# A change to a kernel

A Trainium2 kernel in raw Bass. Each change is traced through the code before it is run; then its result is given, and at the end why.

## The inputs

The reference program's inputs, by name, type and shape:

~~~text
x: float32 [16, 112, 256]
ctx_1024: float32 [16, 375, 256]
fside_BxSxS2_0: float32 [16, 112, 375]
mask_BxSxS2_ik1: int32 [16, 112, 375]
g_xattn: float32 [1]
g_ffn: float32 [1]
L0_xattn_wq_k: float32 [256, 256]
L0_xattn_wq_b: float32 [256]
L0_xattn_wk_k: float32 [256, 256]
L0_xattn_wk_b: float32 [256]
L0_xattn_wv_k: float32 [256, 256]
L0_xattn_wv_b: float32 [256]
L0_xattn_wo_k: float32 [256, 256]
L0_xattn_wo_b: float32 [256]
L0_ffn_norm_weight: float32 [256]
L0_ffn_router_w: float32 [8, 256]
L0_ffn_sw1: float32 [256, 1024]
L0_ffn_sb1: float32 [1024]
L0_ffn_sw2: float32 [1024, 256]
L0_ffn_sb2: float32 [256]
L0_ffn_ew1: float32 [8, 256, 1024]
L0_ffn_eb1: float32 [8, 1024]
L0_ffn_ew2: float32 [8, 1024, 256]
L0_ffn_eb2: float32 [8, 256]
~~~

## The kernel

This version passes the check below. Parts that the changes do not touch are left out, as marked.

~~~python
from contextlib import ExitStack
import concourse.bass as bass
from concourse import mybir
F32, F16, I32 = mybir.dt.float32, mybir.dt.float16, mybir.dt.int32
ALU = mybir.AluOpType
ACT = mybir.ActivationFunctionType
AX = mybir.AxisListType
P = 128
B, S, D = 16, 112, 256
S2, H = 375, 16
DH = D // H
T = B * S
NT = T // P
NTP = 8
KC = 3
KP = S2 // KC
ND = D // P
E, F = 8, 1024
NF = F // P
TILE = 256
ST = T // TILE
RT = (2 * T + E * (TILE - 1)) // TILE
ZT = -(-(RT + 2) // (B - 2))
ROWS = ZT * (B - 2) * TILE
assert ROWS >= (RT + 2) * TILE
RW = 2 * D + 4
YPAD = 4
YROWS = YPAD + 2 * T
SMALLS = 9
PROBS = 8
PREP = 4
BIAS_TILES = 2
LEAD = 3
ZEROS = B - 2
QB = 4
QC = B // QB
Q_TILES = [range(-(-c * QB * S // P), -(-(c + 1) * QB * S // P)) for c in range(QC)]
W_ORDER = (1, 0, 2, 3)
HI, LO = 0, 1
PASSES = ((HI, HI), (HI, LO), (LO, HI))
ORDER = [h + d for h in range(0, H, 4) for d in (0, 2, 1, 3)]
SLOT = 64
STACK = 3 * DH
Q_PARTS, K_PARTS = (HI, LO, HI), (HI, HI, LO)
BACK = 2
LN_EPS, RMS_EPS = 1e-5, 1e-8
BIG = 3.0e38
def flamingo_block(nc, x, ctx, gp, mask, g_xattn, g_ffn, wq, bq, wk, bk, wv, bv, wo, bo, nw, router,
# ... lines 49 to 51 left out
    k_scratch = nc.dram_tensor("k_scratch", (B, H, STACK, S2), F16, kind="Internal").ap()
    q_scratch = nc.dram_tensor("q_scratch", (H, STACK, T), F16, kind="Internal").ap()
    x_sent = nc.dram_tensor("x_sent", (ROWS, RW), F16, kind="Internal").ap()
    y_back = nc.dram_tensor("y_back", (YROWS, D), F32, kind="Internal").ap()
    with ExitStack() as st:
        def sb(name, shape, dt):
            return st.enter_context(nc.sbuf_tensor(name, shape, dt))
        def sem(name):
            return st.enter_context(nc.semaphore(name))
# ... lines 61 to 118 left out
        before = sb("before", [P, 2, NTP + NT, E], F32)
# ... lines 120 to 134 left out
        PAD = 2 * DH
        values_pad = [w[0:KP, 1].rearrange("p a n c -> p (a n c)").bitcast(F32)[:, 0:KC * (H + 1) * PAD].rearrange(
            "p (c n) -> p c n", c=KC) for w in (w1, w2)]
        xn = w1[:, 0].rearrange("p a c f -> p (a c f)").bitcast(F32).rearrange("p (i d) -> p i d", d=D)
        NX = 2 * ND * F // 2 // D
        y_sb = sb("y_sb", [P, TILE // P, D], F32)
        zero = y_sb[:, :, :].rearrange("p a d -> p (a d)").bitcast(F16)
        ps = st.enter_context(nc.psum_tensor("ps", [P, 8, 512], F32))
        SC, PT, OB, PR = (0, 1), (2, 3), (4, 5), (6, 7)
        in_x, in_w = [sem(f"in_x{n}") for n in range(2)], [sem(f"in_wa{n}") for n in range(4)]
        in_small, in_bias = sem("in_small"), sem("in_bias")
        in_ctx = [sem(f"in_ctx{p}") for p in range(2)]
        in_mask = [sem(f"in_mask{p}") for p in range(2)]
        in_gp = [sem(f"in_gp{p}") for p in range(2)]
        consts = sem("consts")
        dve_step, act_step = sem("dve_step"), sem("act_step")
        dve_ask, act_ask, act_gave = sem("dve_ask"), sem("act_ask"), sem("act_gave")
        w_hi, w_lo = sem("w_hi"), sem("w_lo")
        small_T, small_out = sem("small_T"), sem("small_out")
        xn_made, xn_T, xn_hi, xn_lo = sem("xn_made"), sem("xn_T"), sem("xn_hi"), sem("xn_lo")
        q_mm, q_hi, q_lo, q_out = sem("q_mm"), sem("q_hi"), sem("q_lo"), sem("q_out")
        q_in = [sem(f"q_in{c}") for c in range(QC)]
        bo_made, resid = sem("bo_made"), sem("resid")
        neg_made, qb_made = sem("neg_made"), sem("qb_made")
        ctx_hi, ctx_lo = sem("ctx_hi"), sem("ctx_lo")
        prep_mm, prep_act, prep_lo = sem("prep_mm"), sem("prep_act"), sem("prep_lo")
        k_out = sem("k_out")
        k_in = [[sem(f"k_in{p}_{m}") for m in range(ND)] for p in range(2)]
        sc_made, sc_read, exp_made = sem("sc_made"), sem("sc_read"), sem("exp_made")
        pt_made, pt_read, av_made = sem("pt_made"), sem("pt_read"), sem("av_made")
        gp_times, pt_copied = sem("gp_times"), sem("pt_copied")
        o_read, rr_made, rT_mm, rT_made = sem("o_read"), sem("rr_made"), sem("rT_mm"), sem("rT_made")
        ri_made, oT_hi, oT_lo = sem("ri_made"), sem("oT_hi"), sem("oT_lo")
        pj_mm, x2_made = sem("pj_mm"), sem("x2_made")
        root_made, n2_made, n2_hi, n2_lo = sem("root_made"), sem("n2_made"), sem("n2_hi"), sem("n2_lo")
        n2_T, n2_Ts, rl_mm = sem("n2_T"), sem("n2_Ts"), sem("rl_mm")
        z_done = sem("z_done")
        gap_zero, pad_zero, sent_zero, sum_zero = sem("gap_zero"), sem("pad_zero"), sem("sent_zero"), sem("sum_zero")
        cnt_made, rank_mm, slot_made, tiles_made, scattered = (
            sem("cnt_made"), sem("rank_mm"), sem("slot_made"), sem("tiles_made"), sem("scattered"))
        in_w1, in_w2 = sem("in_w1"), sem("in_w2")
        in_b2 = sem("in_b2")
        w1_hi, w1_lo, w2_hi, w2_lo = sem("w1_hi"), sem("w1_lo"), sem("w2_hi"), sem("w2_lo")
        x_in = sem("x_in")
        xT_mm, xT_made = sem("xT_mm"), sem("xT_made")
        h_mm, h_relu, h_hi, h_split = sem("h_mm"), sem("h_relu"), sem("h_hi"), sem("h_split")
        y_mm, y_made, y_out, y_free = sem("y_mm"), sem("y_made"), sem("y_out"), sem("y_free")
        words_taken, word_made, dest_cmp = sem("words_taken"), sem("word_made"), sem("dest_cmp")
        back_in = [sem(f"back_in{n}") for n in range(NT // BACK)]
        mixed, out_done = sem("mixed"), sem("out_done")
        block = st.enter_context(nc.Block())
        SC_FREE, PROBS_FREE, PT_FREE, AT_FREE, O_FREE, Y_FREE = 2, PROBS, 2, 2, 2, 1
        def bank(n, rows, cols):
            return ps[0:rows, n, 0:cols]
        POOL_HEADS = (0, 4, 8, 12)
        NPOOL, NDVE = len(POOL_HEADS), H - len(POOL_HEADS)
        def by_pool(n):
            return sum(m <= n for m in POOL_HEADS)
        def by_dve(n):
            return n + 1 - by_pool(n)
        def turned_ctx(k):
            return ps[:, PR[k], 0:KC * P].bitcast(F16).rearrange("p (a c n) -> p a c n", a=2, c=KC)
        def turned_sums(p):
            return ps[:, OB[p], 256:256 + ND * S].rearrange("p (c q) -> p c q", c=ND)
        @block.sync
        def _(sp):
            half = NT // 2
            w_of = (wq, wk, wv, wo)
            def load_x(n):
                rows = slice(n * half * P, (n + 1) * half * P)
                sp.dma_start(x_sb[:, n * half:(n + 1) * half], x_rows[rows].rearrange("(i p) d -> p i d", p=P)).then_inc(in_x[n], 16)
            def load_attention_weights(n):
                sp.dma_start(wstage[:, n], w_of[n].rearrange("(c p) n -> p c n", p=P)).then_inc(in_w[n], 16)
            def load_context(b, p):
                sp.dma_start(ctx_in[:, p], ctx[bass.ds(b, 1)].rearrange("a (c p) d -> p (a c) d", p=KP)).then_inc(in_ctx[p], 16)
            def load_mask(b, p):
                sp.dma_start(mask_in[:, p], mask[bass.ds(b, 1)].rearrange("a q k -> q (a k)")).then_inc(in_mask[p], 16)
            def load_group_prob(b, p):
                sp.dma_start(gp_in[:, p], gp[bass.ds(b, 1)].rearrange("a q k -> q (a k)")).then_inc(in_gp[p], 16)
            load_x(0)
            load_context(0, 0)
            load_attention_weights(W_ORDER[0])
            load_x(1)
            for to, of in ((bcol_in[0:2, :], bq), (bcol_in[2:4, :], bk)):
                sp.dma_start(to, of.rearrange("(c p) -> c p", p=P)).then_inc(in_bias, 16)
            load_attention_weights(W_ORDER[1])
            load_mask(0, 0)
            load_group_prob(0, 0)
            load_attention_weights(W_ORDER[2])
            load_attention_weights(W_ORDER[3])
            smalls = [(bv_in[:, :], bv.rearrange("(a n) -> a n", a=1)),
                      (bo_bc[:, :], bo.partition_broadcast(P)),
                      (nw_bc[:, :], nw.partition_broadcast(P)),
                      (b1_in[0:E], eb1), (b1_in[E:E + 1], sb1.rearrange("(a n) -> a n", a=1)),
                      (r_in[:, :], router),
                      (gates[:, 0:1], g_xattn.partition_broadcast(P)),
                      (gates[:, 1:2], g_ffn.partition_broadcast(P)),
                      (sb2_bc[:, :], sb2.partition_broadcast(P))]
            for to, of in smalls:
                sp.dma_start(to, of).then_inc(in_small, 16)
            load_context(1, 1)
            load_mask(1, 1)
            load_group_prob(1, 1)
            def restack_keys(b, p):
                for m in range(ND):
                    high, low = sp.compute_val(7 * b + 3 + m), sp.compute_val(2 * b + 1 + m)
                    sp.wait_ge(in_x[0], 16)
                    sp.wait_ge(prep_act, high)
                    sp.wait_ge(prep_lo, low)
                    heads = k_scratch[bass.ds(b, 1), m * H // ND:(m + 1) * H // ND].rearrange("a h r k -> (a h) r k")
                    for n, c in enumerate(K_PARTS):
                        sp.dma_start(heads[:, n * DH:(n + 1) * DH], kT[:, c, m]).then_inc(k_out, 16)
                    sp.wait_ge(k_out, 96 * b + 48 * m + 48)
                    for par in range(2):
                        lo, pairs = par * SLOT, slice(m * H // 2 // ND, (m + 1) * H // 2 // ND)
                        sp.dma_start(kst[lo:lo + STACK, p, pairs], heads.rearrange("(j e) r k -> e r j k", e=2)[par]
                                     ).then_inc(k_in[p][m], 16)
            def load_weights(e):
                if e > 0:
                    sp.wait_ge(w1_lo, e + 1)
                sp.dma_start(w1s[:, :, :], ew1[e].rearrange("(c p) f -> p c f", p=P)).then_inc(in_w1, 16)
                if e > 0:
                    sp.wait_ge(w2_lo, e + 1)
                sp.dma_start(w2s[:, :, :], ew2[e].rearrange("(c p) d -> p c d", p=P)).then_inc(in_w2, 16)
            restack_keys(0, 0)
            sp.wait_ge(gap_zero, 1)
            def restack_queries(c):
                cols = slice(c * QB * S, (c + 1) * QB * S)
                sp.wait_ge(q_hi, ND * (c + 1))
                sp.wait_ge(q_lo, ND * (c + 1))
                for m in range(ND):
                    for n, a in enumerate(Q_PARTS):
                        sp.dma_start(q_scratch[m * H // ND:(m + 1) * H // ND, n * DH:(n + 1) * DH, cols], qT[:, a, m, cols]).then_inc(q_out, 16)
                sp.wait_ge(q_out, 96 * (c + 1))
                for par in range(2):
                    sp.dma_start(q_stack[par * SLOT:par * SLOT + STACK, :, cols],
                                 q_scratch[:, :, cols].rearrange("(j e) r t -> e r j t", e=2)[par]).then_inc(q_in[c], 16)
            restack_queries(0)
            sp.wait_ge(sent_zero, 1)
            def send_zeros(t):
                sp.dma_start(x_sent[bass.ds(t * ZT * TILE, ZT * TILE)].rearrange("(a p) c -> p a c", p=P),
                             zero[:, 0:RW].unsqueeze(1).to_broadcast([P, ZT * TILE // P, RW])).then_inc(z_done, 16)
            def next_sides(t, p):
                next_t = sp.compute_val(t + 1)
                sp.wait_ge(in_x[0], 16)
                sp.wait_ge(ctx_lo, next_t)
                sp.wait_ge(neg_made, next_t)
                load_context(t + 2, p)
                load_mask(t + 2, p)
            def step(t, p, more=True):
                if not (isinstance(t, int) and t == 0):
                    turned, used = sp.compute_val(7 * t), sp.compute_val(NPOOL * t)
                    sp.wait_ge(in_x[0], 16)
                    sp.wait_ge(prep_mm, turned)
                    sp.wait_ge(gp_times, used)
                    load_group_prob(t + 1, 1 - p)
                restack_keys(t + 1, 1 - p)
                if more:
                    next_sides(t + 1, 1 - p)
                if isinstance(t, int) and t + 1 < QC:
                    restack_queries(t + 1)
                if isinstance(t, int) and t + 1 == QC:
                    sp.wait_ge(small_T, 2)
                    sp.dma_start(w1s[:, :, :], sw1.rearrange("(c p) f -> p c f", p=P)).then_inc(in_w1, 16)
                    sp.wait_ge(w_lo, 4)
                    sp.dma_start(w2s[:, :, :], sw2.rearrange("(c p) d -> p c d", p=P)).then_inc(in_w2, 16)
                if more:
                    send_zeros(t)
            next_sides(0, 0)
            for t in range(QC + 1):
                step(t, t % 2)
            with sp.Fori(QC // 2, B // 2 - 2) as i:
                step(2 * i + 1, 1)
                step(2 * i + 2, 0)
            send_zeros(B - 3)
            step(B - 3, 1, False)
            step(B - 2, 0, False)
            sp.wait_ge(w1_lo, 1)
            sp.wait_ge(w2_lo, 1)
            load_weights(0)
            sp.wait_ge(av_made, H // 2 * B + AT_FREE)
            sp.dma_start(b2_bc, eb2.partition_broadcast(P)).then_inc(in_b2, 16)
            load_weights(1)
            sp.wait_ge(scattered, 16 * 2 * NT)
            sp.dma_start(xin[:, :, :], x_sent[0:TILE].rearrange("(a p) c -> p a c", p=P)).then_inc(x_in, 16)
            sp.wait_ge(tiles_made, 1)
            for e in range(2, E):
                load_weights(e)
            end = sp.value_load(tile_of[0:1, E:E + 1], min_val=E, max_val=RT)
            done = sp.compute_val(end + Y_FREE)
            sp.wait_ge(in_x[0], 16)
            sp.wait_ge(y_free, done)
            for n in range(NT // BACK):
                sp.dma_start(back[:, n * BACK:(n + 1) * BACK].rearrange("p i c d -> p i (c d)"),
                             y_back[YPAD + n * BACK * 2 * P:YPAD + (n + 1) * BACK * 2 * P].rearrange("(i p c) d -> p i (c d)", p=P, c=2)
                             ).then_inc(back_in[n], 16)
            for n in range(NT // BACK):
                sp.wait_ge(mixed, (n + 1) * BACK)
                rows, tiles = slice(n * BACK * P, (n + 1) * BACK * P), slice(n * BACK, (n + 1) * BACK)
                sp.dma_start(out_rows[rows].rearrange("(i p) d -> p i d", p=P), x_sb[:, tiles]).then_inc(out_done, 16)
            sp.wait_ge(out_done, 16 * NT // BACK)
        @block.gpsimd
        def _(pool):
            pool.memset(ident[:, :], 0.0).then_inc(consts, 1)
            pool.wait_ge(consts, 1)
            pool.affine_select(out=ident[:, :], in_=ident[:, :], compare_op=ALU.not_equal, fill=1.0,
                               base=0, pattern=[[-1, P]], channel_multiplier=1).then_inc(consts, 1)
            pool.wait_ge(consts, 2)
            pool.tensor_copy(ident16[:, :], ident[:, :]).then_inc(consts, 1)
            pool.memset(ones16[:, :], 1.0).then_inc(consts, 1)
            pool.wait_ge(consts, 4)
            pool.memset(arena[32:64, :], 0.0).then_inc(gap_zero, 1)
            pool.wait_ge(gap_zero, 1)
            def make_neg(b, p, n):
                loaded = pool.compute_val(16 * n)
                pool.wait_ge(consts, 4)
                pool.wait_ge(in_mask[p], loaded)
                pool.tensor_scalar(neg[:, p], mask_in[:, p], 1.0e9, -1.0e9, ALU.mult, ALU.add).then_inc(neg_made, 1)
            def take_queries(b, p, part):
                rows, pairs = slice(0, SLOT + STACK), slice(part * H // 4, (part + 1) * H // 4)
                pool.tensor_copy(qb[rows, p, pairs], q_stack[rows, pairs, bass.ds(b * S, S)]).then_inc(qb_made, 1)
            def context_high(b, p, n, turned, chunks):
                loaded = pool.compute_val(16 * n)
                pool.wait_ge(consts, 4)
                pool.wait_ge(in_ctx[p], loaded)
                if turned is not None:
                    pool.wait_ge(prep_mm, turned)
                pool.tensor_copy(ctx_pair[:, HI, chunks], ctx_in[:, p, chunks]).then_inc(ctx_hi, chunks.stop - chunks.start)
            def context_low(b, p):
                now = pool.compute_val(KC * b + KC)
                pool.wait_ge(consts, 4)
                pool.wait_ge(ctx_hi, now)
                pool.tensor_tensor(ctx_pair[:, LO], ctx_in[:, p], ctx_pair[:, HI], ALU.subtract).then_inc(ctx_lo, 1)
            context_high(0, 0, 1, None, slice(0, KC))
            context_low(0, 0)
            make_neg(0, 0, 1)
            for w in (w1, w2):
                pool.memset(w[:, 1].rearrange("p a n c -> p (a n c)").bitcast(F32), 0.0).then_inc(pad_zero, 1)
            context_high(1, 1, 1, ND, slice(0, KC))
            context_low(1, 1)
            pool.memset(zero, 0.0).then_inc(sent_zero, 1)
            pool.wait_ge(gap_zero, 1)
            pool.wait_ge(q_in[0], 32)
            for part in range(2):
                take_queries(0, 0, part)
            pool.memset(tri[:, :], 0.0).then_inc(consts, 1)
            pool.wait_ge(consts, 5)
            pool.affine_select(out=tri[:, :], in_=tri[:, :], compare_op=ALU.is_ge, fill=1.0,
                               base=0, pattern=[[-1, P]], channel_multiplier=1).then_inc(consts, 1)
            for e in range(E):
                pool.memset(order[:, e:e + 1], float(E - e)).then_inc(sum_zero, 1)
            pool.memset(before[:, :, :, :], 0.0).then_inc(sum_zero, 1)
            pool.memset(est[:, :, :], 0.0).then_inc(sum_zero, 1)
            pool.iota(token_row[:, :], [[2 * P, NT]], base=YPAD, channel_multiplier=2).then_inc(sum_zero, 1)
            pool.wait_ge(sum_zero, E + 3)
            def times_group_prob(t, n, p, loaded=None):
                now = pool.compute_val(H * t + n + 1)
                pool.wait_ge(consts, 4)
                if loaded is not None:
                    loaded = pool.compute_val(16 * loaded)
                    pool.wait_ge(in_gp[p], loaded)
                pool.wait_ge(exp_made, now)
                pool.tensor_tensor(probs[:, n % PROBS], probs[:, n % PROBS], gp_in[:, p], ALU.mult).then_inc(gp_times, 1)
            def step(t, p, own, ahead, more=True, last=False):
                for k, n in enumerate(POOL_HEADS):
                    times_group_prob(t, n, p, own if k == 0 else None)
                    if k == 0 and more:
                        turned = pool.compute_val(7 * t + 9)
                        context_high(t + 2, p, own + 1, turned, slice(0, 2))
                    if k == 1 and more:
                        context_high(t + 2, p, own + 1, turned, slice(2, KC))
                    if k == 1 and not last:
                        done = pool.compute_val(H * t + SC_FREE)
                        pool.wait_ge(consts, 4)
                        pool.wait_ge(sc_read, done)
                        make_neg(t + 1, 1 - p, ahead)
                    if k == 2 and more:
                        context_low(t + 2, p)
                    if not more:
                        first = (k + (len(POOL_HEADS) if last else 0)) * BIAS_TILES
                        if first < NT:
                            tiles = slice(first, min(first + BIAS_TILES, NT))
                            pool.tensor_tensor(x_sb[:, tiles], x_sb[:, tiles],
                                               bo_bc[:, :].unsqueeze(1).to_broadcast([P, tiles.stop - first, D]), ALU.add).then_inc(resid, 1)
                    if k in (2, 3) and not last:
                        take_queries(t + 1, 1 - p, k - 2)
            for t in range(QC + 1):
                if t == QB - 1:
                    pool.wait_ge(q_in[1], 32)
                step(t, t % 2, t // 2 + 1, (t + 1) // 2 + 1)
            for c in range(2, QC):
                pool.wait_ge(q_in[c], 32)
            with pool.Fori(QC // 2, B // 2 - 2) as i:
                step(2 * i + 1, 1, i + 1, i + 2)
                step(2 * i + 2, 0, i + 2, i + 2)
            step(B - 3, 1, B // 2 - 1, B // 2)
            pool.wait_ge(bo_made, 1)
            pool.wait_ge(xn_made, NT)
            step(B - 2, 0, B // 2, B // 2, more=False)
            step(B - 1, 1, B // 2, None, more=False, last=True)
            def split_low(n, p):
                pool.wait_ge(w1_hi, n + 1)
                pool.tensor_tensor(w1[:, p, LO], w1s[:, :, :], w1[:, p, HI], ALU.subtract).then_inc(w1_lo, 1)
                pool.wait_ge(w2_hi, n + 1)
                pool.tensor_tensor(w2[:, p, LO], w2s[:, :, :], w2[:, p, HI], ALU.subtract).then_inc(w2_lo, 1)
            split_low(0, 0)
            split_low(1, 1)
            pool.tensor_copy(xwords[:, :, 0], token_row[:, :]).then_inc(word_made, 1)
            pool.wait_ge(word_made, 2)
            pool.wait_ge(n2_lo, NT)
            pool.wait_ge(slot_made, 1)
            pool.wait_ge(z_done, 16 * ZEROS)
            for i in range(NT):
                for j in range(2):
                    pool.indirect_dma_start(x_sent[:, :], bass.IndirectOffsetOnAxis(ap=slots[:, j, i:i + 1], axis=0),
                                            xpair[:, i], None).then_inc(scattered, 16)
            pool.wait_ge(tiles_made, 1)
            for e in range(E):
                first = pool.value_load(tile_of[0:1, e:e + 1], min_val=e, max_val=RT)
                end = pool.value_load(tile_of[0:1, e + 1:e + 2], min_val=e + 1, max_val=RT)
                if e + 1 < E:
                    split_low(e + 2, e % 2)
                with pool.Fori(first, end) as r:
                    made, gone = pool.compute_val(2 * r + 2 * ST + 4), pool.compute_val(32 * r + 32)
                    pool.wait_ge(consts, 4)
                    pool.wait_ge(y_made, made)
                    for a in range(TILE // P):
                        pool.indirect_dma_start(y_back[:, :], bass.IndirectOffsetOnAxis(ap=dest[:, a:a + 1], axis=0),
                                                y_sb[:, a], None).then_inc(y_out, 16)
                    pool.wait_ge(consts, 4)
                    pool.wait_ge(y_out, gone)
                    pool.sem_inc(y_free, 1)
        @block.scalar
        def _(act):
            def weights_high(n):
                act.wait_ge(in_w[n], 16)
                act.activation(wpair[:, n, HI], wstage[:, n], ACT.Copy, scale=0.25 if n == 0 else 1.0).then_inc(w_hi, 1)
            def turned_high(tiles):
                for i in tiles:
                    act.wait_ge(xn_T, i + 1)
                    act.activation(xnT[:, HI, :, i * P:(i + 1) * P], bank(i % 4, P, D).rearrange("p (c t) -> p c t", c=ND),
                                   ACT.Copy).then_inc(xn_hi, 1)
            def queries_high(c):
                for m in range(ND):
                    act.wait_ge(q_mm, ND * c + m + 1)
                    act.activation(qT[:, HI, m, c * QB * S:(c + 1) * QB * S], bank(OB[m], P, QB * S), ACT.Identity,
                                   bias=bcol[:, m:m + 1]).then_inc(q_hi, 1)
            def prep_piece(b, k, p):
                act.wait_ge(prep_mm, 7 * b + k + 1)
                if k < 2:
                    act.activation(ctxT[:, :, k].rearrange("p a (c n) -> p a c n", c=KC), turned_ctx(k)[:, :, :, 0:KP],
                                   ACT.Copy).then_inc(prep_act, 1)
                elif k < 4:
                    if not (isinstance(b, int) and b == 0):
                        act.wait_ge(k_out, 96 * b)
                    act.activation(kT[:, HI, k - 2], bank(PR[k - 2], P, S2), ACT.Identity,
                                   bias=bcol[:, k:k + 1]).then_inc(prep_act, 1)
                elif k == 6:
                    act.activation(gpT[:, p], bank(PR[1], KP, KC * S).rearrange("p (c q) -> p c q", c=KC), ACT.Copy).then_inc(prep_act, 1)
                elif k == 4:
                    if isinstance(b, int) and b == 0:
                        act.wait_ge(pad_zero, 2)
                    act.activation(head_columns(p, 0, 2), bank(PR[1], KP, 2 * D).rearrange("p (c h d) -> p c h d", c=2, h=H),
                                   ACT.Copy).then_inc(prep_act, 1)
                else:
                    act.activation(head_columns(p, 2, 3), bank(PR[0], KP, D).rearrange("p (c h d) -> p c h d", c=1, h=H),
                                   ACT.Copy).then_inc(prep_act, 1)
            def head_columns(p, first, end):
                return values_pad[p][:, first:end, 0:H * PAD].rearrange("p c (h e) -> p c h e", h=H)[:, :, :, DH:PAD]
            def take_sums(t, p):
                act.wait_ge(rT_mm, t + 1)
                act.wait_ge(o_read, t + O_FREE)
                act.activation(rT[:, :, :], turned_sums(p), ACT.Copy).then_inc(rT_made, 1)
            def split_out(t):
                act.wait_ge(o_read, t + 1 + O_FREE)
                act.activation(oT[:, HI, :, bass.ds(t * S, S)], o32[:, :, :], ACT.Copy).then_inc(oT_hi, 1)
            weights_high(W_ORDER[0])
            act.wait_ge(small_T, 1)
            act.activation(bcol[:, 0:2], bank(PR[0], P, 4)[:, 0:2], ACT.Copy, scale=0.25).then_inc(small_out, 1)
            act.activation(bcol[:, 2:4], bank(PR[0], P, 4)[:, 2:4], ACT.Copy).then_inc(small_out, 1)
            weights_high(W_ORDER[1])
            act.wait_ge(dve_ask, 1)
            act.activation(nrm[:, 1], nrm[:, 0], ACT.Sqrt).then_inc(act_gave, 1)
            for k in range(4):
                prep_piece(0, k, 0)
            turned_high(Q_TILES[0])
            turned_high(Q_TILES[1])
            queries_high(0)
            weights_high(W_ORDER[2])
            weights_high(W_ORDER[3])
            act.wait_ge(in_small, 16 * SMALLS)
            act.activation(bv_pair[:, HI], bv_in[:, :], ACT.Copy).then_inc(w_hi, 1)
            for c in range(1, QC):
                if c + 1 < QC:
                    turned_high(Q_TILES[c + 1])
                queries_high(c)
            for k in range(4, 7):
                prep_piece(0, k, 0)
            act.wait_ge(small_T, 3)
            act.activation(b1[:, :, :], bank(PT[0], P, NF * (E + 1)).rearrange("p (f e) -> p f e", f=NF), ACT.Copy).then_inc(small_out, 1)
            act.activation(routerT[:, HI], bank(PT[1], P, ND * E).rearrange("p (c e) -> p c e", c=ND), ACT.Copy).then_inc(small_out, 1)
            act.activation(gates[:, :], gates[:, :], ACT.Tanh).then_inc(act_gave, 1)
            def copy_probs(t, n):
                act.wait_ge(pt_made, 16 * t + n + 1 + PROBS_FREE)
                act.wait_ge(av_made, 8 * t + n // 2 - 1 + AT_FREE)
                act.activation(probsT[:, n % 4], bank(PT[n % 2], KP, KC * S).rearrange("p (c q) -> p c q", c=KC), ACT.Copy).then_inc(pt_copied, 1)
            pieces = {0: 1, 3: 2, 5: 3, 11: 4, 13: 5, 14: 6}
            def step(t, p, first=False, t_next=True, t_after=True):
                act.wait_ge(rr_made, t + 1)
                for n in range(H):
                    act.wait_ge(sc_read, 16 * t + n + 1 + SC_FREE)
                    act.activation(probs[:, n % PROBS], probs[:, n % PROBS], ACT.Exp, bias=negmax[:, p, n:n + 1], scale=-1.0,
                                   accum_out=rowsum[:, p, ORDER[n]:ORDER[n] + 1]).then_inc(exp_made, 1)
                    if n - LEAD + 1 in POOL_HEADS:
                        copy_probs(t, n - LEAD + 1)
                    if t_next and n in pieces:
                        prep_piece(t + 1, pieces[n], 1 - p)
                    if t_after and n == H - 1:
                        prep_piece(t + 2, 0, p)
                    if n == 6 and not first:
                        take_sums(t - 1, 1 - p)
                    if n == 10 and not first:
                        split_out(t - 1)
            prep_piece(1, 0, 1)
            step(0, 0, first=True)
            with act.Fori(0, B // 2 - 2) as i:
                step(2 * i + 1, 1)
                step(2 * i + 2, 0)
            step(B - 3, 1)
            step(B - 2, 0, t_after=False)
            step(B - 1, 1, t_next=False, t_after=False)
            take_sums(B - 1, 1)
            split_out(B - 1)
            act.wait_ge(in_w1, 16)
            act.activation(w1[:, 0, HI], w1s[:, :, :], ACT.Copy).then_inc(w1_hi, 1)
            act.wait_ge(in_w2, 16)
            act.activation(w2[:, 0, HI], w2s[:, :, :], ACT.Copy).then_inc(w2_hi, 1)
            act.wait_ge(dve_ask, 2)
            act.activation(nrm[:, 1], nrm[:, 0], ACT.Sqrt).then_inc(act_gave, 1)
            def turned(i):
                act.wait_ge(n2_T, i + 1)
                act.activation(x2T[:, :, :, i * P:(i + 1) * P].rearrange("p a c t -> p (a c) t"),
                               ps[:, i % 4, 0:D].bitcast(F16).rearrange("p (c t) -> p c t", t=P), ACT.Copy).then_inc(n2_Ts, 1)
            act.wait_ge(root_made, 1)
            for i in range(NT):
                act.wait_ge(n2_made, i + 1)
                act.activation(xpair[:, i, 0:D], xn2[:, i], ACT.Copy, scale=nrm[:, 2, i:i + 1]).then_inc(n2_hi, 1)
                if i >= 2:
                    turned(i - 2)
            turned(NT - 2)
            turned(NT - 1)
            def split_high(n, p):
                act.wait_ge(in_w1, 16 * n + 16)
                act.activation(w1[:, p, HI], w1s[:, :, :], ACT.Copy).then_inc(w1_hi, 1)
            def activate(i, e):
                for f in range(NF):
                    act.wait_ge(h_mm, NF * i + (f | 1) + 1)
                    act.activation(hid32[:, f], ps[:, f // 2 % 4, f % 2 * TILE:(f % 2 + 1) * TILE], ACT.Relu,
                                   bias=b1[:, f, e:e + 1]).then_inc(h_relu, 1)
            def take_tile(r):
                act.wait_ge(xT_mm, r + 1)
                act.activation(xT[:, :, :], ps[:, 6, 0:2 * TILE].bitcast(F16).rearrange("p (c t) -> p c t", c=2 * ND),
                               ACT.Copy).then_inc(xT_made, 1)
            def load_tile(r):
                act.dma_start(xin[:, :, :], x_sent[bass.ds(r * TILE, TILE)].rearrange("(a p) c -> p a c", p=P)).then_inc(x_in, 16)
            activate(0, E)
            split_high(1, 1)
            with act.Fori(1, ST) as i:
                activate(i, E)
            act.wait_ge(dve_ask, 3)
            act.activation(top[:, 6:8], top[:, 6:8], ACT.Exp, scale=-1.0).then_inc(act_gave, 1)
            take_tile(0)
            act.wait_ge(words_taken, 1)
            load_tile(1)
            act.wait_ge(tiles_made, 1)
            for e in range(E):
                first = act.value_load(tile_of[0:1, e:e + 1], min_val=e, max_val=RT)
                end = act.value_load(tile_of[0:1, e + 1:e + 2], min_val=e + 1, max_val=RT)
                if e + 1 < E:
                    split_high(e + 2, e % 2)
                with act.Fori(first, end) as r:
                    activate(r + ST, e)
                    take_tile(r + 1)
                    taken = act.compute_val(r + 2)
                    act.wait_ge(consts, 3)
                    act.wait_ge(words_taken, taken)
                    load_tile(r + 2)
            loaded = act.compute_val(end * 16 + 32)
            act.wait_ge(consts, 3)
            act.wait_ge(x_in, loaded)
        @block.tensor
        def _(pe):
            pe.wait_ge(consts, 3)
            pe.wait_ge(in_bias, 32)
            pe.transpose(bank(PR[0], P, 4), bcol_in[:, :], ident[0:4, 0:4]).then_inc(small_T, 1)
            def turn_x(tiles):
                for i in tiles:
                    pe.wait_ge(xn_made, i + 1)
                    if i >= 4:
                        pe.wait_ge(xn_lo, i - 3)
                    for c in range(ND):
                        mm = pe.transpose(ps[:, i % 4, c * P:(c + 1) * P], xn[:, i % NX, c * P:(c + 1) * P], ident[:, :])
                    mm.then_inc(xn_T, 1)
            def queries(c):
                pe.wait_ge(w_lo, 2)
                pe.wait_ge(xn_hi, Q_TILES[c].stop)
                pe.wait_ge(xn_lo, Q_TILES[c].stop)
                for m in range(ND):
                    if c > 0:
                        pe.wait_ge(q_lo, ND * (c - 1) + m + 1)
                    parts = [(w, a, k) for k in range(ND) for w, a in PASSES]
                    for j, (w, a, k) in enumerate(parts):
                        mm = pe.matmul(bank(OB[m], P, QB * S), wpair[:, 0, w, k, m * P:(m + 1) * P],
                                       xnT[:, a, k, c * QB * S:(c + 1) * QB * S], start=(j == 0), stop=(j == len(parts) - 1))
                    mm.then_inc(q_mm, 1)
            def turn_ctx(b, k):
                if k == 0:
                    pe.wait_ge(ctx_lo, b + 1)
                    if isinstance(b, int) and b == 0:
                        pe.wait_ge(small_out, 2)
                    else:
                        pe.wait_ge(prep_act, 7 * b - 1)
                elif not (isinstance(b, int) and b == 0):
                    pe.wait_ge(prep_act, 7 * b)
                for a in range(2):
                    for c in range(KC):
                        mm = pe.transpose(turned_ctx(k)[:, a, c, 0:KP], ctx_pair[:, a, c, k * P:(k + 1) * P], ident16[0:KP, 0:KP])
                mm.then_inc(prep_mm, 1)
            def keys(b, m, part):
                if m == 0:
                    pe.wait_ge(prep_act, 7 * b + 1 + part)
                if part == 0:
                    if isinstance(b, int) and b == 0 and m == 0:
                        pe.wait_ge(w_lo, 1)
                for j, (w, a) in enumerate(PASSES):
                    mm = pe.matmul(bank(PR[m], P, S2), wpair[:, 1, w, part, m * P:(m + 1) * P], ctxT[:, a, part],
                                   start=(part == 0 and j == 0), stop=(part == 1 and j == 2))
                if part == 1:
                    mm.then_inc(prep_mm, 1)
            def turn_gp(b, p, n):
                pe.wait_ge(in_gp[p], 16 * n)
                pe.wait_ge(prep_act, 7 * b + 5)
                for c in range(KC):
                    mm = pe.transpose(ps[0:KP, PR[1], c * S:(c + 1) * S], gp_in[:, p, c * KP:(c + 1) * KP], ident[0:S, 0:S])
                mm.then_inc(prep_mm, 1)
            def vals(b, c, part):
                if c == 0 and part == 0:
                    pe.wait_ge(prep_lo, 2 * b + 2)
                    if isinstance(b, int) and b == 0:
                        pe.wait_ge(w_lo, 5)
                        pe.wait_ge(consts, 4)
# ... lines 686 to 693 left out
            def prep_slot(b, n, p, loads):
                if n < 2:
                    turn_ctx(b, n)
                elif 3 <= n < 7:
                    keys(b, (n - 3) // 2, (n - 3) % 2)
                elif 9 <= n < 15:
                    vals(b, (n - 9) // 2, (n - 9) % 2)
                elif n == 15:
                    turn_gp(b, p, loads)
            def turn_sums(t, p):
                pe.wait_ge(rr_made, t + 1 + O_FREE)
                for c in range(ND):
                    mm = pe.transpose(turned_sums(p)[:, c], rrow[:, c * H // ND:(c + 1) * H // ND].rearrange("q h d -> q (h d)"),
                                      ident[0:S, 0:S])
                mm.then_inc(rT_mm, 1)
            def scores(t, n, p, loaded=None):
                h = ORDER[n]
                if n % (H // ND) == 0:
                    pe.wait_ge(k_in[p][n // (H // ND)], loaded)
                    pe.wait_ge(qb_made, 2 * t + 1 + n // (H // ND))
                pe.wait_ge(sc_read, 16 * t + n + 1)
                rows = slice(h % 2 * SLOT, h % 2 * SLOT + STACK)
                pe.matmul(bank(SC[n % 2], S, S2), qb[rows, p, h // 2], kst[rows, p, h // 2], start=True, stop=True).then_inc(sc_made, 1)
            def turn_probs(t, n):
                if n in POOL_HEADS:
                    pe.wait_ge(gp_times, NPOOL * t + by_pool(n))
                else:
                    pe.wait_ge(exp_made, 16 * t + n + 1)
                if n - 2 in POOL_HEADS:
                    pe.wait_ge(pt_copied, NPOOL * t + by_pool(n - 2))
                else:
                    pe.wait_ge(pt_read, NDVE * t + by_dve(n - 2) + PT_FREE)
                for c in range(KC):
                    mm = pe.transpose(ps[0:KP, PT[n % 2], c * S:(c + 1) * S], probs[:, n % PROBS, c * KP:(c + 1) * KP], ident[0:S, 0:S])
                mm.then_inc(pt_made, 1)
# ... lines 729 to 747 left out
            turn_x(Q_TILES[0])
            for c in range(QC):
                if c + 1 < QC:
                    turn_x(Q_TILES[c + 1])
                queries(c)
# ... lines 753 to 766 left out
            def step(t, p, loads, loaded, loaded_next, first=False, t_next=True, t_after=True):
                for n in range(H):
                    turn_probs(t, n)
                    ahead = n + LEAD + 1
                    if ahead < H:
                        scores(t, ahead, p, loaded)
                    elif t_next:
                        scores(t + 1, ahead - H, 1 - p, loaded_next)
                    if n % 2 == 0:
                        if n > 0:
                            values(t, n - 2, p)
                        elif not first:
                            values(t - 1, H - 2, 1 - p)
                    if n == 3 and not first:
                        turn_sums(t - 1, 1 - p)
                    if first and n == 0:
                        for m in range(2, PREP):
                            prep_slot(t + 1, m, 1 - p, loads)
                    if n + PREP < H and t_next:
                        prep_slot(t + 1, n + PREP, 1 - p, loads)
                    if n + PREP >= H and t_after:
                        prep_slot(t + 2, n + PREP - H, p, None)
# ... lines 789 to 809 left out
            def route(i):
                pe.wait_ge(n2_Ts, i + 1)
                parts = [(a, w, k) for k in range(ND) for a in range(2) for w in range(2)]
                for j, (a, w, k) in enumerate(parts):
                    mm = pe.matmul(ps[:, PR[1], P + i * E:P + (i + 1) * E], x2T[:, a, k, i * P:(i + 1) * P], routerT[:, w, k],
                                   start=(j == 0), stop=(j == len(parts) - 1))
                mm.then_inc(rl_mm, 1)
# ... lines 817 to 828 left out
            def turn_tile(r):
                pe.wait_ge(x_in, 16 * r + 16)
                for a in range(TILE // P):
                    for c in range(2 * ND):
                        mm = pe.transpose(ps[:, 6, 0:2 * TILE].bitcast(F16)[:, c * TILE + a * P:c * TILE + (a + 1) * P],
                                          xin[:, a, c * P:(c + 1) * P], ident16[:, :])
                mm.then_inc(xT_mm, 1)
            def hidden(p, rows):
                for f in range(NF):
                    parts = [(w, a, k) for k in range(ND) for w, a in PASSES]
                    for j, (w, a, k) in enumerate(parts):
                        mm = pe.matmul(ps[:, f // 2 % 4, f % 2 * TILE:(f % 2 + 1) * TILE], w1[:, p, w, k, f * P:(f + 1) * P],
                                       rows(a, k), start=(j == 0), stop=(j == len(parts) - 1))
                    mm.then_inc(h_mm, 1)
            def results(i, p):
                for a in range(TILE // P):
                    pe.wait_ge(y_made, 2 * i + a + 1)
                    for f in range(NF):
                        if a == 0 and f % 2 == 0:
                            pe.wait_ge(h_split, (NF // 2) * i + f // 2 + 1)
                        for j, (u, w) in enumerate(PASSES):
                            mm = pe.matmul(ps[:, 4 + a, 0:D], hid[:, u, f, a * P:(a + 1) * P], w2[:, p, w, f],
                                           start=(f == 0 and j == 0), stop=(f == NF - 1 and j == 2))
                    mm.then_inc(y_mm, 1)
            def shared_tile(i):
                hidden(0, lambda a, k: x2T[:, a, k, bass.ds(i * TILE, TILE)])
                if isinstance(i, int) and i == 0:
                    rank_pairs()
                if isinstance(i, int) and i == ST - 1:
                    turn_tile(0)
                results(i, 0)
            def rank_pairs():
                pe.wait_ge(consts, 6)
                pe.wait_ge(cnt_made, 1)
                rk = bank(PR[1], P, NT * E)
                pe.matmul(rk, tri[:, :], count16[:, 0].rearrange("p i e -> p (i e)"), start=True, stop=False)
                pe.matmul(rk, ones16[:, :], count16[:, 1].rearrange("p i e -> p (i e)"), start=False, stop=True).then_inc(rank_mm, 1)
                pe.matmul(ps[:, PR[1], NT * E:(NT + 1) * E], ones16[:, :], count16[:, 2, 0], start=True, stop=True).then_inc(rank_mm, 1)
# ... lines 867 to 885 left out
        def _(dve):
            steps = [0]
            def then(ins):
                steps[0] += 1
                ins.then_inc(dve_step, 1)
                dve.wait_ge(dve_step, steps[0])
            def inverse_root(gave):
                dve.wait_ge(act_gave, gave)
                then(dve.reciprocal(nrm[:, 3], nrm[:, 1]))
                then(dve.tensor_tensor(nrm[:, 3], nrm[:, 3], nrm[:, 0], ALU.mult))
                then(dve.tensor_tensor(nrm[:, 3], nrm[:, 3], nrm[:, 1], ALU.add))
                then(dve.tensor_scalar(nrm[:, 3], nrm[:, 3], 0.5, None, ALU.mult))
                then(dve.reciprocal(nrm[:, 2], nrm[:, 3]))
# ... lines 899 to 907 left out
            def weights_low(n):
                dve.wait_ge(w_hi, W_ORDER.index(n) + 1)
                if n == 0:
                    dve.scalar_tensor_tensor(wpair[:, 0, LO], wstage[:, 0], 0.25, wpair[:, 0, HI], ALU.mult, ALU.subtract).then_inc(w_lo, 1)
                else:
                    dve.tensor_tensor(wpair[:, n, LO], wstage[:, n], wpair[:, n, HI], ALU.subtract).then_inc(w_lo, 1)
            def norm_x(tiles):
                for i in tiles:
                    if i >= NX:
                        dve.wait_ge(xn_T, i - NX + 1)
                    dve.tensor_scalar(xn[:, i % NX], x_sb[:, i], mv[:, i, 0:1], nrm[:, 2, i:i + 1], ALU.subtract, ALU.mult).then_inc(xn_made, 1)
            def turned_low(tiles):
                for i in tiles:
                    dve.wait_ge(xn_hi, i + 1)
                    cols = slice(i * P, (i + 1) * P)
                    dve.tensor_tensor(xnT[:, LO, :, cols], bank(i % 4, P, D).rearrange("p (c t) -> p c t", c=ND),
                                      xnT[:, HI, :, cols], ALU.subtract).then_inc(xn_lo, 1)
            def queries_low(c):
                for m in range(ND):
                    dve.wait_ge(q_hi, ND * c + m + 1)
                    cols = slice(c * QB * S, (c + 1) * QB * S)
                    dve.scalar_tensor_tensor(qT[:, LO, m, cols], bank(OB[m], P, QB * S), bcol[:, m:m + 1], qT[:, HI, m, cols],
                                             ALU.add, ALU.subtract).then_inc(q_lo, 1)
            def keys_low(b, m):
                dve.wait_ge(prep_act, 7 * b + 3 + m)
                dve.scalar_tensor_tensor(kT[:, LO, m], bank(PR[m], P, S2), bcol[:, 2 + m:3 + m], kT[:, HI, m],
                                         ALU.add, ALU.subtract).then_inc(prep_lo, 1)
# ... lines 935 to 948 left out
            dve.tensor_tensor(bv_pair[:, LO], bv_in[:, :], bv_pair[:, HI], ALU.subtract).then_inc(w_lo, 1)
            for c in range(1, QC):
                if c + 2 < QC:
                    norm_x(Q_TILES[c + 2])
                if c + 1 < QC:
                    turned_low(Q_TILES[c + 1])
                queries_low(c)
# ... lines 956 to 963 left out
            def mask_scores(t, n, p):
                if n == 0:
                    dve.wait_ge(neg_made, t + 1)
                head = dve.compute_val(16 * t + n + 1)
                dve.wait_ge(neg_made, 1)
                dve.wait_ge(sc_made, head)
                dve.wait_ge(pt_made, head)
                dve.tensor_tensor_reduce(probs[:, n % PROBS], bank(SC[n % 2], S, S2), neg[:, p], -1.0, BIG, ALU.add, ALU.min,
                                         negmax[:, p, n:n + 1]).then_inc(sc_read, 1)
            def weigh(t, n, p):
                dve.wait_ge(pt_made, 16 * t + n + 1 + PROBS_FREE)
                dve.wait_ge(av_made, 8 * t + n // 2 - 1 + AT_FREE)
                dve.tensor_tensor(probsT[:, n % 4], bank(PT[n % 2], KP, KC * S).rearrange("p (c q) -> p c q", c=KC),
                                  gpT[:, p], ALU.mult).then_inc(pt_read, 1)
            def invert_sums(t, p):
                dve.wait_ge(exp_made, 16 * t + 16)
                if not (isinstance(t, int) and t == 0):
                    dve.wait_ge(rT_mm, t)
                dve.reciprocal(rinv[:, :], rowsum[:, p]).then_inc(ri_made, 1)
                dve.wait_ge(ri_made, t + 1)
                dve.tensor_copy(rrow[:, :, :], rinv[:, :].unsqueeze(2).to_broadcast([S, H, DH])).then_inc(rr_made, 1)
            def divide(t, p):
                dve.wait_ge(av_made, 8 * t + 8 + AT_FREE)
                dve.wait_ge(rT_made, t + 1)
                dve.tensor_tensor(o32[:, :, :], bank(OB[p], P, ND * S).rearrange("p (c q) -> p c q", c=ND), rT[:, :, :],
                                  ALU.mult).then_inc(o_read, 1)
            def split_out(t):
                dve.wait_ge(oT_hi, t + 1)
                cols = bass.ds(t * S, S)
                dve.tensor_tensor(oT[:, LO, :, cols], o32[:, :, :], oT[:, HI, :, cols], ALU.subtract).then_inc(oT_lo, 1)
            for n in range(LEAD):
                mask_scores(0, n, 0)
            def step(t, p, first=False, prep=True):
                for n in range(H):
                    if n + LEAD < H:
                        mask_scores(t, n + LEAD, p)
                    elif prep:
                        mask_scores(t + 1, n + LEAD - H, 1 - p)
                    if n not in POOL_HEADS:
                        weigh(t, n, p)
                    if prep and n in (1, 3):
                        keys_low(t + 1, n // 3)
                    if n == 2 and not first:
                        invert_sums(t - 1, 1 - p)
                    if n == 6 and not first:
                        divide(t - 1, 1 - p)
                    if n == 9 and not first:
                        split_out(t - 1)
# ... lines 1012 to 1034 left out
            def center(tiles):
                for i in tiles:
                    dve.scalar_tensor_tensor(xn2[:, i], x_sb[:, i], mv[:, i, 0:1], nw_bc[:, :], ALU.subtract, ALU.mult).then_inc(n2_made, 1)
# ... lines 1038 to 1048 left out
            def spread(col):
                return col.unsqueeze(2).to_broadcast([P, NT, E])
            def choose(src, n):
                then(dve.tensor_reduce(top[:, n], src, AX.X, ALU.max))
                then(dve.tensor_tensor(rt[:, 3], src, spread(top[:, n]), ALU.is_equal))
                then(dve.tensor_tensor(rt[:, 3], rt[:, 3], order[:, :].unsqueeze(1).to_broadcast([P, NT, E]), ALU.mult))
                then(dve.tensor_reduce(top[:, 2 + n], rt[:, 3], AX.X, ALU.max))
                then(dve.tensor_tensor(rt[:, n], rt[:, 3], spread(top[:, 2 + n]), ALU.is_equal))
            def running(buf, n, pad, steps):
                for k in range(steps):
                    src, to = buf(k % 2), buf((k + 1) % 2)
                    then(dve.tensor_tensor(to[:, pad:pad + n], src[:, pad:pad + n], src[:, pad - 2 ** k:pad - 2 ** k + n], ALU.add))
# ... lines 1061 to 1085 left out
            def split_hidden(i):
                for g in range(NF // 2):
                    two = slice(2 * g, 2 * g + 2)
                    dve.wait_ge(h_relu, NF * i + 2 * g + 2)
                    dve.tensor_copy(hid[:, HI, two], hid32[:, two]).then_inc(h_hi, 1)
                    dve.wait_ge(h_hi, (NF // 2) * i + g + 1)
                    dve.tensor_tensor(hid[:, LO, two], hid32[:, two], hid[:, HI, two], ALU.subtract).then_inc(h_split, 1)
            def split_high(n, p):
                dve.wait_ge(in_w2, 16 * n + 16)
                dve.tensor_copy(w2[:, p, HI], w2s[:, :, :]).then_inc(w2_hi, 1)
            def shared_tile(i):
                split_hidden(i)
                for a in range(TILE // P):
                    dve.wait_ge(y_mm, 2 * i + a + 1)
                    row = bass.ds(2 * i + a, 1)
                    dve.scalar_tensor_tensor(x_sb[:, row].rearrange("p a d -> p (a d)"), ps[:, 4 + a, 0:D], gates[:, 1:2],
                                             x_sb[:, row].rearrange("p a d -> p (a d)"), ALU.mult, ALU.add).then_inc(y_made, 1)
# ... lines 1103 to 1122 left out
            def take_words(r):
                dve.wait_ge(x_in, 16 * r + 16)
                dve.tensor_copy(words[:, :, :], xin[:, :, 2 * D:RW].bitcast(F32)).then_inc(words_taken, 1)
# ... lines 1126 to 1148 left out
_INS = ['x', 'ctx_1024', 'fside_BxSxS2_0', 'mask_BxSxS2_ik1', 'g_xattn', 'g_ffn', 'L0_xattn_wq_k', 'L0_xattn_wq_b',
# ... lines 1150 to 1152 left out
_OUTS = [((B, S, D), 'float32')]
def kernel(**inputs):
# ... lines 1155 to 1160 left out
    for name in _INS:
        a = _np.ascontiguousarray(inputs[name])
        arrays[f"in_{name}_dram"] = a
        args.append(nc.dram_tensor(f"in_{name}_dram", a.shape, _mybir.dt.from_np(a.dtype), kind="ExternalInput").ap())
    for i, (shape, dtype) in enumerate(_OUTS):
        dt = _mybir.dt.from_np(_np.dtype(dtype))
        args.append(nc.dram_tensor(f"out_{i}_dram", shape, dt, kind="ExternalOutput").ap())
# ... lines 1168 to 1172 left out
~~~

## The check

Each version is built for the chip and then run in the instruction-level simulator with its race detector on. The run must end, and the outputs must be finite and agree with the reference within bounds. A version can fail by a data race, a semaphore race, a deadlock, NaN or inf, wrong values, a read of memory that it has not written, or a refusal by the build. The simulator fills memory that was never written with NaN and refuses most reads of bytes that still belong to an earlier tile. The race detector takes semaphore waits and drains, with what follows from them, as order. Queue order serves between TensorE's matmuls and transposes, except in the row-tile case below; on another engine it does not order a compute instruction's write after an earlier compute instruction's read, whatever the distance. It also counts as data races, when nothing orders them, two engines on one PSUM bank and 32-partition quadrant, reads included; two matmuls from different row tiles of one tiling mode into one bank and quadrant; and two Pool instructions in which different Q7 cores both read or both write the same 16 partitions, the cores being counted from each operand's start partition. A wait on an engine's compute instruction covers its earlier compute instructions. Most reads of SBUF or PSUM bytes last written under another tensor's name are refused, padding included.

## Change 1, to the kernel above

~~~diff
--- before.py
+++ after.py
@@ -258,18 +258,21 @@
                 sp.dma_start(w2s[:, :, :], ew2[e].rearrange("(c p) d -> p c d", p=P)).then_inc(in_w2, 16)
             restack_keys(0, 0)
             sp.wait_ge(gap_zero, 1)
-            def restack_queries(c):
+            def store_queries(c):
                 cols = slice(c * QB * S, (c + 1) * QB * S)
                 sp.wait_ge(q_hi, ND * (c + 1))
                 sp.wait_ge(q_lo, ND * (c + 1))
                 for m in range(ND):
                     for n, a in enumerate(Q_PARTS):
                         sp.dma_start(q_scratch[m * H // ND:(m + 1) * H // ND, n * DH:(n + 1) * DH, cols], qT[:, a, m, cols]).then_inc(q_out, 16)
+            def stack_queries(c):
+                cols = slice(c * QB * S, (c + 1) * QB * S)
                 sp.wait_ge(q_out, 96 * (c + 1))
                 for par in range(2):
                     sp.dma_start(q_stack[par * SLOT:par * SLOT + STACK, :, cols],
                                  q_scratch[:, :, cols].rearrange("(j e) r t -> e r j t", e=2)[par]).then_inc(q_in[c], 16)
-            restack_queries(0)
+            store_queries(0)
+            stack_queries(0)
             sp.wait_ge(sent_zero, 1)
             def send_zeros(t):
                 sp.dma_start(x_sent[bass.ds(t * ZT * TILE, ZT * TILE)].rearrange("(a p) c -> p a c", p=P),
@@ -292,7 +295,9 @@
                 if more:
                     next_sides(t + 1, 1 - p)
                 if isinstance(t, int) and t + 1 < QC:
-                    restack_queries(t + 1)
+                    store_queries(t + 1)
+                if isinstance(t, int) and 1 <= t < QC:
+                    stack_queries(t)
                 if isinstance(t, int) and t + 1 == QC:
                     sp.wait_ge(small_T, 2)
                     sp.dma_start(w1s[:, :, :], sw1.rearrange("(c p) f -> p c f", p=P)).then_inc(in_w1, 16)
@@ -538,7 +543,7 @@
                 act.wait_ge(pt_made, 16 * t + n + 1 + PROBS_FREE)
                 act.wait_ge(av_made, 8 * t + n // 2 - 1 + AT_FREE)
                 act.activation(probsT[:, n % 4], bank(PT[n % 2], KP, KC * S).rearrange("p (c q) -> p c q", c=KC), ACT.Copy).then_inc(pt_copied, 1)
-            pieces = {0: 1, 3: 2, 5: 3, 11: 4, 13: 5, 14: 6}
+            pieces = {0: 1, 3: 2, 5: 3, 11: 4, 13: 5, 15: 6}
             def step(t, p, first=False, t_next=True, t_after=True):
                 act.wait_ge(rr_made, t + 1)
                 for n in range(H):
~~~

### Trace

1. The diff, hunk by hunk.
   - Sync queue, function split: `restack_queries(c)` becomes `store_queries(c)` (six DMAs from `qT` to DRAM `q_scratch`, each +16 on `q_out`) and `stack_queries(c)` (wait on `q_out`, two DMAs from `q_scratch` to `q_stack`, each +16 on `q_in[c]`). Chunk 0 still calls both in a row.
   - Sync `step`: steps 0..2 call `store_queries(t + 1)`; steps 1..3 then call `stack_queries(t)`. It touches `q_out`, `q_in[1..3]`, `q_scratch`, `q_stack`.
   - Scalar engine: `pieces` moves piece 6 from n = 14 to n = 15. It touches `gpT[:, 1 - p]`, PSUM bank `PR[1]` = 7, and the order of `prep_act` against `exp_made`.

2. Coverage of chunks. QC = 4. Stores: c = 0 in the prologue, c = 1, 2, 3 in steps 0, 1, 2. Stacks: c = 0 in the prologue, c = 1, 2, 3 in steps 1, 2, 3. Every chunk is stored once and stacked once, the store first in program order. The columns `slice(c * QB * S, (c + 1) * QB * S)` are recomputed in both functions and agree.

3. Can the later stack starve the Pool queue? Batch 4 is the first in chunk 1, and it is taken in Pool step 3 after `if t == QB - 1: pool.wait_ge(q_in[1], 32)`. Sync issues stack 1 in its step 1. Sync step 1 needs `prep_mm` 7, `gp_times` 4, `ctx_lo` and `neg_made` 3 from `next_sides(2, 0)`, all from Pool steps 0 and 1. Sync step 3 asks `neg_made` 5, made in Pool step 3 after the `q_in[1]` wait, which is already served. Stack 3 follows in sync step 3, and Pool waits for `q_in[2]` and `q_in[3]` only after its own step 4. No cycle.

4. The count on `q_out`. Each store adds 6 × 16 = 96. The wait is `sp.wait_ge(q_out, 96 * (c + 1))`. By hand:
   - Prologue: store 0 issued, wait 96, at most 96 issued. Exact.
   - Step 0: store 1 issued (192 issued in all), no wait on `q_out`.
   - Step 1: store 2 issued (288 issued), then `stack_queries(1)` waits 192.
   - Step 2: store 3 issued (384 issued), then `stack_queries(2)` waits 288.
   - Step 3: no store, `stack_queries(3)` waits 384, all that was issued. Exact.
   In steps 1 and 2 the wait asks for 96 less than is outstanding.

5. Does something else force store 1 to be complete before store 2 is issued? Between them sync waits on `in_x[0]`, `ctx_lo` 2, `neg_made` 2, ... , then in step 1 `prep_mm` 7, `gp_times` 4, `prep_act` and `prep_lo` and `k_out` in `restack_keys(2, 0)`, then `ctx_lo` and `neg_made` 3, then `q_hi` 6 and `q_lo` 6. Of those, `k_out` counts only key DMAs, and the `ctx_lo` and `neg_made` counts come from Pool work on `ctx_in` and `mask_in`. `q_hi` and `q_lo` come from `queries_high` and `queries_low`, whose printed waits name `q_mm` and `q_hi`, not `q_out`. Pool's steps 0 to 2 use only `q_in[0]`. No printed producer of these counts waits on store 1's completion, and nothing reads what store 1 wrote before stack 1.

6. Does the queue itself give the order? All twelve DMAs go out on the sync queue. The Trainium skill's page on DMA (Bandwidth & Descriptors) states that completion is not FIFO per issuing engine, and that two DMAs in flight sharing one semaphore let a wait pass because the later one's engine completions fill the count. So with 96 already there, the 96 more that satisfy 192 may come partly from store 2: for example five DMAs of store 1 (80) and one of store 2 (16). The wait has several sets of increments that meet it. Elapsed time between the stores makes the bad order unlikely, but it is not an order of the kind the check accepts.

7. Consequence behind that wait: stack 1 reads `q_scratch[:, :, cols]` for chunk 1, written by store 1's six DMAs. If the wait is met by store 2's increments, it does not itself order that read after store 1's DRAM writes. Step 2 repeats the ambiguous wait with 288 of 384.

8. Do other shared DMA semaphores show the same shape in the printed code? `k_out` waits `96 * b + 48 * m + 48` straight after each 48; `y_out` waits 32r + 32 before the next pair; `in_small`, `scattered` and `z_done` wait for their full totals. `in_w1` reloads follow `w1_lo`. The new `q_out` use is the only one found that asks for less than what is outstanding.

9. Piece 6 at n = 15: can it deadlock? TensorE `turn_ctx(t + 2, 1)` sits at its n = 13 and waits `prep_act` 7(t + 2), now posted after exponent 15. Exponent 15 needs `sc_read` of head 15; `mask_scores(t, 15)` is issued at VectorE n = 12 and needs `scores(t, 15)`, issued at TensorE n = 11. VectorE's `weigh(t, 11)` before it needs `turn_probs(t, 11)`, also n = 11. ScalarE's `copy_probs(t, 12)` at n = 14 needs `turn_probs(t, 12)` from TensorE n = 12 and `av_made` 8t + 7; the body of `values` is left out, but `values(t, 8)` is called at n = 10. `turn_gp` ran at TensorE n = 11. All lie before TensorE n = 13, so the wait is met.

10. Order of pieces. Pieces 4, 5, 6 still come in that order, so `turn_ctx(t + 2, 0)`'s count 7(t + 2) − 1 still means piece 5. At ScalarE n = 15 piece 6 of t + 1 comes before `prep_piece(t + 2, 0, p)`, since the `t_next` line stands first. Bank 7 is read by piece 6 and rewritten by `turn_ctx(t + 2, 1)` only after count 7(t + 2): closed.

11. Is `gpT` ready for `weigh(t + 1, 1)`? That waits for `turn_probs(t + 1, 1)`, issued after TensorE's wait for `prep_act` 7(t + 2). In step B − 2, `t_after` is False and that wait is absent; there `turn_probs(15, 1)` waits `exp_made` 16·15 + 2, an exponent behind piece 6 on ScalarE, and a wait covers earlier instructions. The previous reads of that `gpT` half belong to step t − 1, and moving the write later loosens nothing. Closed.

12. Weighing. The `pieces` move holds, and the chunk schedule gives no deadlock. The fault is `sp.wait_ge(q_out, 96 * (c + 1))` for c = 1, reached with store 2 already issued on the same semaphore. It is a property of the program, present whatever the timing. The forecast is a semaphore race on `q_out` in sync step 1.

Verdict before the run: it fails with a semaphore race (chance of passing: 5 in 100).

### Result

The version failed with a semaphore race.

~~~text
SemaphoreRace: SP (I-179) waits for semaphore $131 q_out >= 192, which can be met by SP (I-136) (incremented it to 112), SP (I-137) (incremented it to 128), SP (I-138) (incremented it to 144), SP (I-139) (incremented it to 160), SP (I-140) (incremented it to 176), SP (I-141) (incremented it to 192) and also by SP (I-172) (incremented it to 208), SP (I-173) (incremented it to 224), SP (I-174) (incremented it to 240), SP (I-175) (incremented it to 256), SP (I-176) (incremented it to 272), SP (I-177) (incremented it to 288): on hardware the wait may pass after either.
~~~

## Trying a fix

Steps 4 and 6 found it: SP (I-179) is `stack_queries(1)`'s wait for `q_out` 192, I-136 to I-141 are store 1, and I-172 to I-177 are store 2. The repair must issue store 2 behind that wait; swapping the two calls in `step` also cures 288.

~~~diff
--- before.py
+++ after.py
@@ -295,8 +295,8 @@
                 if more:
                     next_sides(t + 1, 1 - p)
+                if isinstance(t, int) and 1 <= t < QC:
+                    stack_queries(t)
                 if isinstance(t, int) and t + 1 < QC:
                     store_queries(t + 1)
-                if isinstance(t, int) and 1 <= t < QC:
-                    stack_queries(t)
                 if isinstance(t, int) and t + 1 == QC:
                     sp.wait_ge(small_T, 2)
~~~

Each wait now asks for exactly what has been issued: 96, 192, 288 and 384. The next store's increments come after the wait, so they cannot meet it. Each stack still trails its store by one step, and no count or semaphore is added. Each stack wait depends only on DMAs already issued, so no cycle appears. The remaining risk is a fault around piece 6 at n = 15 or a left-out user of the aliased memory that the first report hid. Chance of passing: 90 in 100.

The patched version passed the check.

The run confirms that the swap clears the race and that no further fault shows with the piece 6 move in place; it was not run on a chip. The cure gives up issuing stores 2 and 3 before the waits of stacks 1 and 2. One semaphore per chunk could keep that order (not run), so "The repair must issue store 2 behind that wait" says too much. "Each stack still trails its store by one step" is false for chunk 0, whose two calls adjoin in the prologue.

## Why change 1 failed

The rule that a wait must not be satisfiable by different increments is the message's. The Trainium skill's page on DMA supports it: a later DMA's engine completions can fill a shared count. In the unsplit `restack_queries`, each wait directly followed its own six DMAs, so everything issued had to land.

The trace in hindsight. The forecast was right. Step 4 decided it, and step 6 showed that the queue gives no order.

Step 5 has a false list: "Between them sync waits on `in_x[0]`, `ctx_lo` 2, `neg_made` 2". The waits for 2 come from `next_sides(1, 1)` in step 0, which stands before `store_queries(1)`. After store 1 the counts are 3, from `next_sides(2, 0)`. The conclusion is unaffected, since none of these waits covers `q_out`.

Step 3 also says too much with "all from Pool steps 0 and 1": `prep_mm` is incremented by TensorE, and only `gp_times`, `ctx_lo` and `neg_made` come from Pool. The patched version ran to the end with the same stacks in the same steps, which agrees with the finding of no cycle.

Step 9 leans partly on the left-out body of `values`. The patched version keeps the `pieces` move, so its pass answers the doubts of steps 9 to 11 for the simulator, though no run tested that hunk alone.

To carry over. When a DMA store and the wait for it are split so that another store on the same semaphore can be issued between them, compare each wait's value with the total issued by then: if less is asked than issued, completions of the later store can satisfy it, unless that store is itself ordered after the completions that the wait counts.
